# A change to a kernel

A Trainium2 kernel in Tile for eight cores. Each change is traced through the code before it is run; then its result is given, and at the end why.

## The inputs

From the reference program:

~~~python
kernel_name = 'mk_hybrid_d1_jaxref_r8_488964'
~~~

The reference program's inputs, by name, type and shape, before any split over the cores:

~~~text
L0_attn_a_x: bfloat16 [8, 256, 128]
L0_attn_a_Wq: bfloat16 [128, 128]
L0_attn_a_Wk: bfloat16 [128, 128]
L0_attn_a_Wv: bfloat16 [128, 128]
L0_attn_a_Wo: bfloat16 [128, 128]
L0_attn_a_bo: bfloat16 [128]
L0_attn_b_Wqkv: bfloat16 [384, 128]
L0_attn_b_bqkv: bfloat16 [384]
L0_attn_b_Wo: bfloat16 [128, 128]
L0_attn_b_bo: bfloat16 [128]
L0_ffn_router_w: bfloat16 [16, 128]
L0_ffn_bias: bfloat16 [16]
L0_ffn_gate_w: bfloat16 [16, 128, 128]
L0_ffn_up_w: bfloat16 [16, 128, 128]
L0_ffn_down_w: bfloat16 [16, 128, 128]
L0_ffn_sh_gate_w: bfloat16 [128, 256]
L0_ffn_sh_up_w: bfloat16 [128, 256]
L0_ffn_sh_down_w: bfloat16 [256, 128]
~~~

## The kernel

This version passes the check below.

~~~python
import numpy as np
import concourse.bass as bass
import concourse.tile as tile
from concourse import mybir
from concourse.kernels.custom_comms.mesh import tile_mesh_allgather_device
F32 = mybir.dt.float32
BF = mybir.dt.bfloat16
HF = mybir.dt.float16
ALU = mybir.AluOpType
ACT = mybir.ActivationFunctionType
AX = mybir.AxisListType
ET = mybir.EngineType
EXPS = "natural_log_exp_and_others"
SILUS = "silu_and_others"
ATT_ORDER = (
    "pq:2 pk:3 q0v k0a k2v k3a k1a p1_2:4|p1_3:5 pv:6 rr2 q1a q3a rr3 p1_1:7|p1_0:3 vba p1_13:4 rr1 q2a "
    "rr0 p1_4:5|p1_6:6 rr6 mt00:2 ma00w rr4 p1_7:7|p1_5:3 rr7 p2_1:6|p1_12:2 p2_3:5 ex1 rr5 p2_2:7 ex3 "
    "rr12 p1_10:6 ex2 mt10:3 rr13 ma10w p2_0:5|p1_9:2 rr10 mt30:7 ex0 ma30h p2_5:4|p1_11:3 rr9 ex5 "
    "p2_7:5|p1_8:6 p2_13:7 rr11 ex7 ex13 rr8 p2_4:2|p1_14:4 ex4 p2_12:5|p1_15:3 rr14 mt20:7 ex12 p2_6:6 "
    "ma20w rr15 ex6 p2_8:2|p2_10:4 mt31:5 ex8 ma31h ex10 p2_9:7|p2_11:3 ex9 p2_14:6|p2_15:2 av6 av7 ex11 "
    "av2 av0 av10 av1 ex14 av4 av5 av9 av12 av3 ex15 av13 av11 av8 av14 av15 "
).split()
WARM1 = 0
WARM2 = 0
LAST_DOWN = 6
MOE_ORDER = (
    "pl:1 h3:2 tanh h8:3 sc s2 h7:4 silu3 prA h5:5 prB red silu7 h2:6 mx1 h1:7 mx0 sk1 silu8 u7:1 sk0 e1 "
    "u2:2 e0 wv1 silu2 u5:4 wv0 tt7 h0:3 silu1 h4:6 rec silu0 u8:1 c41 c40 tt2 silu4 pcT:7 u0:3 cT tt8 "
    "h6:6 silu5 cbm7:2,7 tt0 u3:1 cb7 u1:5 tt5 silu6 cbm1:3,2 g27p cb8 tt1 u6:6 u4:4 cb2 tt3 g28p "
    "cbm5:7,5 cb1 tt4 cbm3:2,1 cb5 d7 g22v g21p cb6 d0 tt6 d2 cb3 d8 g25v cb4 g26p g23v d1 d5 g24v d3 d4 "
    "d6 "
).split()
def input_shard_spec():
    return {"L0_attn_a_x": (("core_a", "core_b", "hbm"), None, None)}
def _consts():
    import ml_dtypes
    p = np.arange(128)
    ident = np.eye(128, dtype=np.float32)
    causal = (np.arange(64)[None, :] >= (p % 64)[:, None]).astype(np.float32)
    blk = np.zeros((128, 16, 9), np.float32)
    blk[p, p // 8, :] = 1.0
    sel = (np.arange(16)[None, :] == (p % 32)[:, None]).astype(np.float32)
    hm = (((p // 8) % 4)[:, None] == np.arange(4)[None, :]).astype(np.float32)
    er = ((p % 32)[:, None] == (8 * ((np.arange(4) + 1) % 4))[None, :]).astype(np.float32)
    bfc = np.concatenate([ident, causal, blk.reshape(128, 144), sel], axis=1).astype(ml_dtypes.bfloat16)
    fc = np.concatenate([hm, hm / np.sqrt(8.0), er], axis=1).astype(np.float32)
    return bfc, fc
def kernel(tc, ins, outs):
    nc = tc.nc
    out = outs[0]
    V, S, G, T = nc.vector, nc.scalar, nc.gpsimd, nc.tensor
    bfc_np, fc_np = _consts()
    bfc_d = nc.inline_tensor(bfc_np, name="bfc")
    fc_d = nc.inline_tensor(fc_np, name="fcst")
    with tc.sbuf_pool(name="w", bufs=1) as wp, tc.sbuf_pool(name="act", bufs=1) as ap, tc.sbuf_pool(
        name="roll", bufs=4
    ) as rp, tc.psum_pool(name="ps", bufs=1) as pp:
        every = wp.tile([128, 8, 256], BF, name="every")
        res = pp.tile([128, 512], F32, tag="res", name="res")
        def bank(i, name, dt=F32):
            return pp.tile([128, 512 if dt == F32 else 1024], dt, tag=f"b{i}", name=name)
        dma = nc.sync.dma_start
        x0 = wp.tile([128, 2, 128], BF, name="x0")
        dma(x0[:], ins["L0_attn_a_x"][0].rearrange("(p c) d -> p c d", c=2))
        wa = wp.tile([128, 4, 128], BF, name="wa")
        bfc = wp.tile([128, 352], BF, name="bfc_s")
        dma(bfc[:], bfc_d[:])
        for i, k in ((1, "Wk"), (0, "Wq"), (2, "Wv"), (3, "Wo")):
            dma(wa[:, i, :], ins["L0_attn_a_" + k][:, :])
        ident = bfc[:, 0:128]
        causal = bfc[:, 128:192]
        blk = bfc[:, 192:336]
        sel = bfc[:, 336:352]
        fcst = wp.tile([128, 12], F32, name="fcst_s")
        dma(fcst[:], fc_d[:])
        hm = fcst[:, 0:4]
        hms = fcst[:, 4:8]
        er = fcst[:, 8:12]
        bo = wp.tile([1, 2, 128], BF, name="bo_s")
        dma(bo[:, 0, :], ins["L0_attn_a_bo"][:].unsqueeze(0))
        rw = wp.tile([16, 128], BF, name="rw")
        dma(rw[:], ins["L0_ffn_router_w"][:, :])
        rb = wp.tile([128, 16], BF, name="rb")
        dma(rb[:], ins["L0_ffn_bias"][:].unsqueeze(0).to_broadcast([128, 16]))
        gw = wp.tile([128, 18, 128], BF, name="gw")
        uw = wp.tile([128, 18, 128], BF, name="uw")
        dw = wp.tile([128, 18, 128], BF, name="dw")
        for t, k in ((gw, "sh_gate_w"), (uw, "sh_up_w")):
            dma(t[:, 0:2, :].rearrange("p e f -> p (e f)"), ins["L0_ffn_" + k][:, :])
        dma(dw[:, 0:2, :], ins["L0_ffn_sh_down_w"].rearrange("(e d) f -> d e f", e=2))
        wb = wp.tile([128, 4, 128], BF, name="wb")
        bqb = wp.tile([128, 4], BF, name="bqb")
        def experts(hf):
            for t, k in ((gw, "gate_w"), (uw, "up_w"), (dw, "down_w")):
                dma(t[:, 2 + 8 * hf : 10 + 8 * hf, :], ins["L0_ffn_" + k][8 * hf : 8 * hf + 8].rearrange("e d f -> d e f"))
        experts(0)
        wqkv = ins["L0_attn_b_Wqkv"].rearrange("(h c d) i -> c h d i", h=16, c=3, d=8)
        bqkv = ins["L0_attn_b_bqkv"].rearrange("(h c d) -> c h d", h=16, c=3, d=8)
        for c in range(3):
            dma(wb[:, c, :], wqkv[c])
            dma(bqb[:, c : c + 1], bqkv[c].unsqueeze(2))
        dma(wb[:, 3, :], ins["L0_attn_b_Wo"][:, :])
        experts(1)
        dma(bo[:, 1, :], ins["L0_attn_b_bo"][:].unsqueeze(0))
        with tc.manual_schedule(engines={ET.PE, ET.Activation, ET.DVE, ET.Pool}):
            S.preload_act_table_set(EXPS)
            zer = wp.tile([128, 256], HF, name="zer")
            G.memset(zer[:], 0.0)
            eps = wp.tile([128, 1], F32, name="eps")
            G.memset(eps[:], 1e-5)
            one1 = wp.tile([1, 128], BF, name="one1")
            G.memset(one1[:], 1.0)
            va = wp.tile([128, 2, 16, 9], HF, name="va")
            G.memset(va[:], 1.0)
            identh = wp.tile([128, 128], HF, name="identh")
            vb = wp.tile([128, 2, 16, 9], HF, name="vb")
            Mj = [wp.tile([128, 2, 128], HF, name=f"M{j}") for j in range(4)]
            rt = {}
            junk = {}
            def warm_bank(i):
                junk[0] = bank(i, "junk")
            def warm(n, w=256):
                for _ in range(n):
                    T.matmul(junk[0][:, 0:w], zer[:, 0:128], zer[:, 0:w], start=True, stop=True, skip_group_check=True)
            def late_memsets():
                G.memset(vb[:], 1.0)
                for j in range(4):
                    G.memset(Mj[j][:], 0.0)
                for tag in "bd":
                    rt[tag] = dict(
                        gs=ap.tile([128, 2, 8], F32, name="gs" + tag),
                        c4=ap.tile([128, 2, 4, 32], HF, name="c4" + tag),
                        sm=ap.tile([128, 2, 17], F32, name="smk" + tag),
                        sc=ap.tile([128, 2, 17], F32, name="sc" + tag),
                    )
                    G.memset(rt[tag]["gs"][:], -1e30)
                    G.memset(rt[tag]["c4"][:], 0.0)
                    G.memset(rt[tag]["sm"][:], 1e30)
                    G.memset(rt[tag]["sc"][:], 2e-20)
            def layernorm(x, tag, banks, jb, natural=False, mid=None, post=None, fill=(0, 0, 0)):
                st = ap.tile([128, 2, 6], F32, name="st" + tag)
                mv = ap.tile([128, 2, 2], F32, name="mv" + tag)
                rs = ap.tile([128, 2], F32, name="rs" + tag)
                xc = ap.tile([128, 2, 128], HF, name="xc" + tag)
                xn = ap.tile([128, 2, 128], HF, name="xn" + tag)
                xT = ap.tile([128, 256], HF, name="xT" + tag)
                warm_bank(jb)
                for c in range(2):
                    V.bn_stats(st[:, c, :], x[c])
                for c in range(2):
                    V.bn_aggr(mv[:, c, :], st[:, c, :])
                S.activation(rs[:], mv[:, :, 1], ACT.Ln, bias=eps[:])
                S.activation(rs[:], rs[:], ACT.Exp, scale=-0.5)
                if post is not None:
                    post()
                for c in range(2):
                    V.tensor_scalar(xc[:, c, :], x[c], mv[:, c, 0:1], None, op0=ALU.subtract)
                if mid is not None:
                    mid()
                warm(fill[0])
                pt = [bank(banks[c], f"xt{c}", HF) for c in range(2)]
                for c in range(2):
                    V.tensor_scalar(xn[:, c, :], xc[:, c, :], rs[:, c : c + 1], None, op0=ALU.mult)
                    T.transpose(pt[c][:, 0:128], xn[:, c, :], identh[:])
                    warm(fill[1 + c])
                for c in range(2):
                    dst = xT[:].rearrange("p (t c) -> p c t", c=2)[:, c, :] if natural else xT[:, c * 128 : c * 128 + 128]
                    V.tensor_copy(dst, pt[c][:, 0:128])
                return xT
            resc = [res[:, 0:128], res[:, 128:256]]
            waT = wp.tile([128, 512], BF, name="waT")
            warm_bank(7)
            warm(8)
            pw = bank(1, "pw", BF)
            def wa_t(i):
                T.transpose(pw[:, i * 128 : i * 128 + 128], wa[:, i, :], ident)
            def a_mid():
                G.tensor_copy(identh[:], ident)
                wa_t(1)
                wa_t(0)
                S.copy(waT[:, 0:256], pw[:, 0:256])
            xT = layernorm([x0[:, 0, :], x0[:, 1, :]], "a", (2, 3), 7, natural=True, mid=a_mid, fill=(2, 0, 1))
            wa_t(2)
            T.matmul(res[:, 0:256], ident, x0[:].rearrange("p c d -> p (c d)"), start=True, stop=False, skip_group_check=True)
            S.copy(waT[:, 256:384], pw[:, 256:384])
            pk, pq, pvv = bank(4, "pk"), bank(5, "pq"), bank(6, "pv")
            T.matmul(pk[:, 0:256], waT[:, 128:256], xT[:], start=True, stop=True)
            T.matmul(pq[:, 0:256], waT[:, 0:128], xT[:], start=True, stop=True)
            for c in range(2):
                T.matmul(pvv[:, c * 128 : c * 128 + 128], xT[:, c * 128 : c * 128 + 128], waT[:, 256:384], start=True, stop=True)
            wa_t(3)
            T.matmul(
                res[:, 0:256].rearrange("p (c d) -> p c d", c=2),
                one1[:],
                bo[:, 0:1, :].to_broadcast([1, 2, 128]),
                start=False,
                stop=False,
                skip_group_check=True,
            )
            warm(4)
            rk = ap.tile([128, 256], HF, name="rk")
            ek = ap.tile([128, 256], HF, name="ek")
            mq = ap.tile([128, 256], HF, name="mq")
            eq = ap.tile([128, 256], HF, name="eq")
            kT = ap.tile([128, 256], HF, name="kTa")
            qT = ap.tile([128, 256], HF, name="qTa")
            ktok = ap.tile([128, 2, 128], HF, name="ktok")
            km = ap.tile([128, 4, 256], HF, name="km")
            S.activation(rk[:], pk[:, 0:256], ACT.Relu, scale=-1.0)
            V.tensor_scalar(mq[:], pq[:, 0:256], 0.0, None, op0=ALU.min)
            S.activation(ek[:], rk[:], ACT.Exp, scale=-1.0)
            S.activation(eq[:], mq[:], ACT.Exp)
            V.scalar_tensor_tensor(kT[:], pk[:, 0:256], 0.0, ek[:], op0=ALU.max, op1=ALU.add)
            V.scalar_tensor_tensor(qT[:], pq[:, 0:256], 0.0, eq[:], op0=ALU.max, op1=ALU.add)
            S.copy(waT[:, 384:512], pw[:, 384:512])
            S.activation(km[:, 3, :], kT[:], ACT.Identity, scale=hm[:, 3:4])
            for j in range(3):
                V.tensor_scalar(km[:, j, :], kT[:], hm[:, j : j + 1], None, op0=ALU.mult)
            pkt = bank(2, "pkt", HF)
            for c in range(2):
                T.transpose(pkt[:, c * 128 : c * 128 + 128], kT[:, c * 128 : c * 128 + 128], identh[:])
            warm(2)
            S.copy(ktok[:].rearrange("p c d -> p (c d)"), pkt[:, 0:256])
            S.copy(va[:, :, :, 0:8], pvv[:, 0:256].rearrange("p (c h d) -> p c h d", c=2, d=8))
            sbt = (3, 4, 5, 1)
            sbanks = [bank(sbt[b], f"sb{b}") for b in range(4)]
            sm = [ap.tile([128, 8, 64], HF, name=f"sm{b}") for b in range(4)]
            def scores(c):
                for j in (0, 1, 3, 2):
                    for par in range(2):
                        t0 = c * 128 + par * 64
                        for b in (3, 0, 2, 1):
                            T.matmul(
                                sbanks[b][64 * par : 64 * par + 64, (c * 4 + j) * 64 : (c * 4 + j) * 64 + 64],
                                km[32 * b : 32 * b + 32, j, t0 : t0 + 64],
                                qT[32 * b : 32 * b + 32, t0 : t0 + 64],
                                start=True,
                                stop=True,
                            )
            scores(0)
            scores(1)
            pst = bank(6, "pst")
            va2 = va[:].rearrange("p c h e -> p c (h e)")
            T.matmul(pst[:, 0:144], ktok[0:64, 0, :], va2[0:64, 0, :], start=True, stop=True)
            T.matmul(pst[:, 144:288], ktok[:, 0, :], va2[:, 0, :], start=True, stop=True)
            T.matmul(pst[:, 288:432], ktok[:, 0, :], va2[:, 0, :], start=True, stop=False)
            T.matmul(pst[:, 288:432], ktok[0:64, 1, :], va2[0:64, 1, :], start=False, stop=True)
            stt = ap.tile([128, 3, 144], HF, name="stt")
            smr = ap.tile([128, 4, 8, 64], HF, name="smr")
            cm4 = causal.unsqueeze(1).to_broadcast([128, 4, 64])
            def sbv(b, c):
                return sbanks[b][:, c * 256 : c * 256 + 256].rearrange("p (j e) -> p j e", j=4)
            def sbcopy(b, c):
                S.copy(smr[:, b, 4 * c : 4 * c + 4, :], sbv(b, c))
            def mask(eng, b, c, raw):
                src = smr[:, b, 4 * c : 4 * c + 4, :] if raw else sbv(b, c)
                eng.tensor_tensor(sm[b][:, 4 * c : 4 * c + 4, :], src, cm4, op=ALU.mult)
            def rows_of(par):
                return slice(64 * par, 64 * par + 64)
            def inter(c, par):
                T.matmul(
                    pav[c][par][rows_of(par), 0:144],
                    qT[:, c * 128 + par * 64 : c * 128 + par * 64 + 64],
                    stt[:, c * 2 + par - 1, :],
                    start=False,
                    stop=True,
                    skip_group_check=True,
                )
            def av_heads(b, c, first):
                for j in range(4):
                    h = 4 * b + j
                    for par in range(2):
                        T.matmul(
                            pav[c][par][rows_of(par), h * 9 : h * 9 + 9],
                            sm[b][rows_of(par), c * 4 + j, :],
                            va[rows_of(par), c, h, :],
                            start=(first and j == 0),
                            stop=True,
                            skip_group_check=True,
                        )
            for c in range(2):
                sbcopy(3, c)
                sbcopy(2, c)
                sbcopy(1, c)
                mask(V, 0, c, False)
                mask(G, 3, c, True)
                mask(V, 2, c, True)
                mask(V, 1, c, True)
                if c == 0:
                    V.tensor_tensor(
                        stt[:],
                        pst[:, 0:432].rearrange("p (c e) -> p c e", c=3),
                        blk.unsqueeze(1).to_broadcast([128, 3, 144]),
                        op=ALU.mult,
                    )
            den = ap.tile([128, 2, 16], F32, name="den")
            oa = ap.tile([128, 2, 16, 8], HF, name="oa")
            oT = ap.tile([128, 256], HF, name="oTa")
            pav = []
            pvs = []
            ot = []
            for c in range(2):
                pav.append([bank((2, 3)[c], f"pav{c}0"), bank((7, 5)[c], f"pav{c}1")])
                pv = [pav[c][par][:, 0:144].rearrange("p (h e) -> p h e", h=16) for par in range(2)]
                for b in (0, 2, 1, 3):
                    av_heads(b, c, b == 0)
                if c == 0:
                    inter(0, 1)
                    warm_bank(6)
                else:
                    inter(1, 0)
                    inter(1, 1)
                warm(1)
                pvs.append(pv)
            wbT = wp.tile([128, 512], BF, name="wbT")
            rwT = wp.tile([128, 16], BF, name="rwT")
            pwb = bank(1, "wtb", BF)
            for i in range(4):
                T.transpose(pwb[:, i * 128 : i * 128 + 128], wb[:, i, :], ident)
            T.transpose(pwb[:, 512:528], rw[:], ident[0:16, 0:16])
            for c in range(2):
                for par in range(2):
                    r = rows_of(par)
                    V.tensor_scalar(den[r, c, :], pvs[c][par][r, :, 8], 1e-5, None, op0=ALU.add)
            for c in range(2):
                V.reciprocal(den[:, c, :], den[:, c, :])
            for c in range(2):
                for par in range(2):
                    r = rows_of(par)
                    V.tensor_tensor(
                        oa[r, c], pvs[c][par][r, :, 0:8], den[r, c, :].unsqueeze(2).to_broadcast([64, 16, 8]), op=ALU.mult
                    )
            late_memsets()
            rb2 = wp.tile([128, 2, 16], F32, name="rb2")
            for c in range(2):
                G.tensor_scalar(rb2[:, c, :], rb[:], 2.0, 3.0, op0=ALU.mult, op1=ALU.add)
            for c in range(2):
                ot.append(bank((1, 2)[c], f"ot{c}", HF))
                T.transpose(ot[c][:, 0:128], oa[:, c].rearrange("p h d -> p (h d)"), identh[:])
                V.tensor_copy(oT[:, c * 128 : c * 128 + 128], ot[c][:, 0:128])
                warm(2)
            S.copy(wbT[:], pwb[:, 0:512])
            S.copy(rwT[:], pwb[:, 512:528])
            oTc = oT[:].rearrange("p (t c) -> p c t", c=2)
            for c in range(2):
                T.matmul(resc[c], oTc[:, c, :], waT[:, 384:512], start=False, stop=True, skip_group_check=True)
            bq32 = wp.tile([128, 4], F32, name="bq32")
            bqh = wp.tile([128, 8], F32, name="bqh")
            G.tensor_copy(bq32[:, 0:3], bqb[:, 0:3])
            for j in range(4):
                G.tensor_tensor(bqh[:, j : j + 1], bq32[:, 0:1], hms[:, j : j + 1], op=ALU.mult)
                G.tensor_tensor(bqh[:, 4 + j : 5 + j], bq32[:, 1:2], hm[:, j : j + 1], op=ALU.mult)
                G.tensor_tensor(bqh[:, 4 + j : 5 + j], bqh[:, 4 + j : 5 + j], er[:, j : j + 1], op=ALU.add)
            def moe(tag, mid, fill):
                R = rt[tag]
                xT = layernorm(resc, "m" + tag, (6, 7), 5, mid=mid, post=lambda: S.preload_act_table_set(SILUS), fill=fill)
                ph, pu, aa, gg, gc = {}, {}, {}, {}, {}
                def h_mm(i, bk):
                    ph[i] = bank(bk[0], "ph")
                    for k in range(2):
                        T.matmul(ph[i][:, k * 256 : k * 256 + 256], gw[:, 2 * i + k, :], xT[:], start=True, stop=True)
                def u_mm(i, bk):
                    pu[i] = bank(bk[0], "pu")
                    for k in range(2):
                        T.matmul(pu[i][:, k * 256 : k * 256 + 256], uw[:, 2 * i + k, :], xT[:], start=True, stop=True)
                def silu(i):
                    aa[i] = rp.tile([128, 512], HF, name="a_silu", bufs=9)
                    S.activation(aa[i][:], ph[i][:], ACT.Silu)
                def tt(i):
                    gg[i] = rp.tile([128, 512], HF, name="g_act", bufs=9)
                    V.tensor_tensor(gg[i][:], aa[i][:], pu[i][:], op=ALU.mult)
                pcb, cb = {}, {}
                def cb_mm(i0, bk):
                    for i in (i0, i0 + 1):
                        pcb[i] = bank(bk[i - i0], "pcb")
                    for k in range(2):
                        for i in (i0, i0 + 1):
                            b = (i - 1) % 4
                            e = 2 * i + k - 2
                            T.matmul(
                                pcb[i][:, k * 256 : k * 256 + 256],
                                sel[32 * b : 32 * b + 32, e : e + 1].to_broadcast([32, 128]),
                                cT[32 * b : 32 * b + 32, :],
                                start=True,
                                stop=True,
                            )
                def cb_copy(i):
                    cb[i] = rp.tile([128, 512], HF, name="cb", bufs=8)
                    S.copy(cb[i][:], pcb[i][:])
                def g2(i, eng):
                    gc[i] = rp.tile([128, 512], HF, name="g2", bufs=8)
                    eng.tensor_tensor(gc[i][:], gg[i][:], cb[i][:], op=ALU.mult)
                def down(i):
                    g = gg[i] if i == 0 else gc[i]
                    for k in range(2):
                        for c in range(2):
                            T.matmul(
                                resc[c],
                                g[:, k * 256 + c * 128 : k * 256 + c * 128 + 128],
                                dw[:, 2 * i + k, :],
                                start=False,
                                stop=(i == LAST_DOWN and k == 1),
                                skip_group_check=True,
                            )
                gs, c4, smk, sc = R["gs"], R["c4"], R["sm"], R["sc"]
                th = ap.tile([128, 2, 16], F32, name="th" + tag)
                s2 = ap.tile([128, 8, 2, 4], F32, name="s2" + tag)
                prs = ap.tile([128, 8, 6], F32, name="prs" + tag)
                m8 = ap.tile([128, 2, 8], F32, name="m8" + tag)
                e8 = ap.tile([128, 2, 8], F32, name="e8" + tag)
                wv = ap.tile([128, 2, 17], F32, name="wv" + tag)
                ws = ap.tile([128, 2], F32, name="ws" + tag)
                cT = ap.tile([128, 256], HF, name="cT" + tag)
                def routing(step):
                    if step == "s2":
                        V.tensor_tensor(
                            s2[:],
                            th[:].rearrange("p c (g a) -> p (c g) a", a=4).unsqueeze(2).to_broadcast([128, 8, 2, 4]),
                            rb2[:].rearrange("p c (g a) -> p (c g) a", a=4).unsqueeze(2).to_broadcast([128, 8, 2, 4]),
                            op=ALU.add,
                        )
                    elif step in ("prA", "prB"):
                        s2f = s2[:].rearrange("p g r a -> p g (r a)")
                        lo, w, sh = (0, 4, 1) if step == "prA" else (4, 2, 2)
                        V.tensor_tensor(prs[:, :, lo : lo + w], s2f[:, :, 0:w], s2f[:, :, sh : sh + w], op=ALU.add)
                    elif step == "red":
                        V.tensor_reduce(gs[:, :, 0:4], prs[:].rearrange("p (c g) s -> p c g s", c=2), axis=AX.X, op=ALU.max)
                    elif step == "rec":
                        V.reciprocal(ws[:], ws[:])
                    else:
                        c = int(step[-1])
                        step = step[:-1]
                        if step == "mx":
                            V.max(m8[:, c, :], gs[:, c, :])
                        elif step == "sk":
                            V.scalar_tensor_tensor(
                                smk[:, c, 0:16].rearrange("p (g a) -> p g a", a=4),
                                gs[:, c, 0:4].unsqueeze(2).to_broadcast([128, 4, 4]),
                                m8[:, c, 1:2],
                                s2[:, 4 * c : 4 * c + 4, 0, :],
                                op0=ALU.is_ge,
                                op1=ALU.mult,
                            )
                        elif step == "e":
                            V.max(e8[:, c, :], smk[:, c, 0:16])
                        elif step == "wv":
                            V.scalar_tensor_tensor(
                                wv[:, c, :],
                                smk[:, c, :],
                                e8[:, c, 3:4],
                                sc[:, c, :],
                                op0=ALU.is_ge,
                                op1=ALU.mult,
                                accum_out=ws[:, c : c + 1],
                            )
                        else:
                            V.tensor_scalar(
                                c4[:, c, :, 0:16],
                                wv[:, c, 0:16].unsqueeze(1).to_broadcast([128, 4, 16]),
                                ws[:, c : c + 1],
                                2.5,
                                op0=ALU.mult,
                                op1=ALU.mult,
                            )
                for item in MOE_ORDER:
                    name, _, bk = item.partition(":")
                    bk = [int(x) for x in bk.split(",")] if bk else []
                    if name == "pl":
                        pl = bank(bk[0], "pl")
                        for c in range(2):
                            T.matmul(pl[:, c * 16 : c * 16 + 16], xT[:, c * 128 : c * 128 + 128], rwT[:], start=True, stop=True)
                    elif name == "tanh":
                        S.activation(th[:], pl[:, 0:32].rearrange("p (c e) -> p c e", c=2), ACT.Tanh, scale=0.5)
                    elif name == "sc":
                        S.activation(sc[:, :, 0:16], th[:], ACT.Identity, bias=1.0)
                    elif name == "pcT":
                        pc = bank(bk[0], "pc", HF)
                        for c in range(2):
                            T.transpose(pc[:, c * 128 : c * 128 + 128], c4[:, c, :, :].rearrange("p b e -> p (b e)"), identh[:])
                    elif name == "cT":
                        S.copy(cT[:], pc[:, 0:256])
                    elif name.startswith("cbm"):
                        cb_mm(int(name[3:]), bk)
                    elif name.startswith("cb"):
                        cb_copy(int(name[2:]))
                    elif name.startswith("silu"):
                        silu(int(name[4:]))
                    elif name.startswith("tt"):
                        tt(int(name[2:]))
                    elif name.startswith("g2"):
                        g2(int(name[2]), G if name[3] == "p" else V)
                    elif name[0] == "h":
                        h_mm(int(name[1:]), bk)
                    elif name[0] == "u":
                        u_mm(int(name[1:]), bk)
                    elif name[0] == "d":
                        down(int(name[1:]))
                    else:
                        routing(name)
                if tag == "b":
                    S.preload_act_table_set(EXPS)
            moe("b", None, (6, 1, 1))
            xT = layernorm(resc, "c", (6, 7), 5, fill=(6, 1, 1))
            T.matmul(
                res[:, 0:256].rearrange("p (c d) -> p c d", c=2),
                one1[:],
                bo[:, 1:2, :].to_broadcast([1, 2, 128]),
                start=False,
                stop=False,
                skip_group_check=True,
            )
            kj = ap.tile([128, 4, 256], HF, name="kj")
            qj = ap.tile([128, 4, 256], HF, name="qj")
            q2 = ap.tile([128, 4, 256], HF, name="q2")
            pav = bank(1, "pavb")
            pb, pr, pms, cpt = {}, {}, {}, {}
            def evac(kind, j, act):
                src, dst, bcol, mk, hcol = (pb["pq"], qj, 0, hms, j) if kind == "q" else (pb["pk"], kj, 1, hm, 4 + j)
                if act:
                    S.activation(dst[:, j, :], src[:, 0:256], ACT.Identity, bias=bqh[:, hcol : hcol + 1], scale=mk[:, j : j + 1])
                else:
                    V.tensor_scalar(
                        dst[:, j, :], src[:, 0:256], mk[:, j : j + 1], bqh[:, hcol : hcol + 1], op0=ALU.mult, op1=ALU.add
                    )
            def score(kind, n, half):
                j, b = n // 4, n % 4
                rows = slice(32 * b, 32 * b + 32)
                t = pb[kind + str(n)]
                cols = slice(half * 256, half * 256 + 256)
                blk_ = slice(half * 128, half * 128 + 128)
                if kind == "p1_":
                    T.matmul(t[:, cols], qj[rows, j, blk_], kj[rows, j, :], start=True, stop=True)
                else:
                    T.matmul(t[:, cols], kj[rows, j, blk_], q2[rows, j, :], start=True, stop=True)
            def neg_max(n, raw):
                j, b = n // 4, n % 4
                col = 32 * b + 8 * ((j + 1) % 4)
                src = raw if raw is not None else pb["p1_" + str(n)][:].rearrange("p (c k) -> p c k", c=2)
                V.tensor_reduce(Mj[j][:, :, col], src, axis=AX.X, op=ALU.max, negate=True)
            def av_b(n):
                j, b = n // 4, n % 4
                h = 4 * b + j
                for c in range(2):
                    for kt in range(2):
                        T.matmul(
                            pav[:, c * 144 + h * 9 : c * 144 + h * 9 + 9],
                            pr[n][:, kt, c * 128 : c * 128 + 128],
                            vb[:, kt, h, :],
                            start=(kt == 0),
                            stop=(kt == 1),
                            skip_group_check=True,
                        )
            def keep_warm(w):
                if w:
                    T.matmul(res[:, 256 : 256 + w], zer[:, 0:128], zer[:, 0:w], start=False, stop=True, skip_group_check=True)
            def split(tok):
                m = 3 if tok[:3] in ("p1_", "p2_") else 2
                return tok[:m], tok[m:]
            for item in ATT_ORDER:
                toks = [x.partition(":") for x in item.split("|")]
                for tok, _, bk in toks:
                    if bk:
                        pb[tok] = bank(int(bk), tok, HF if tok[:2] == "mt" else F32)
                name = toks[0][0]
                head, arg = split(name)
                if name == "pq" or name == "pk":
                    lo = 0 if name == "pq" else 128
                    T.matmul(pb[name][:, 0:256], wbT[:, lo : lo + 128], xT[:], start=True, stop=True)
                elif name == "pv":
                    for c in range(2):
                        T.matmul(
                            pb["pv"][:, c * 128 : c * 128 + 128], xT[:, c * 128 : c * 128 + 128], wbT[:, 256:384], start=True, stop=True
                        )
                elif name[:2] == "vb":
                    vsrc = pb["pv"][:, 0:256].rearrange("p (c h d) -> p c h d", c=2, d=8)
                    (S.copy if name[2] == "a" else V.tensor_copy)(vb[:, :, :, 0:8], vsrc)
                elif name[0] in "kq" and name[1].isdigit():
                    evac(name[0], int(name[1]), name[2] == "a")
                elif head in ("p1_", "p2_"):
                    for half in range(2):
                        for tok, _, _ in toks:
                            hd, n = split(tok)
                            score(hd, int(n), half)
                    if head == "p1_":
                        keep_warm(WARM1)
                elif head == "cp":
                    n = int(arg)
                    cpt[n] = [rp.tile([128, 2, w], HF, name=f"cp{w}", bufs=3) for w in (256, 128, 64)]
                    S.copy(cpt[n][0][:], pb["p1_" + arg][:].rearrange("p (c k) -> p c k", c=2))
                elif head in ("po", "pp"):
                    a, o = cpt[int(arg)][0 if head == "po" else 1 :][:2]
                    w = 128 if head == "po" else 64
                    G.tensor_tensor(o[:], a[:, :, 0:w], a[:, :, w : 2 * w], op=ALU.max)
                elif head == "rr":
                    neg_max(int(arg), cpt[int(arg)][2][:] if int(arg) in cpt else None)
                elif head == "mt":
                    j = int(arg[0])
                    for c in range(2):
                        T.transpose(pb[name][:, c * 128 : c * 128 + 128], Mj[j][:, c, :], identh[:])
                elif head == "ma":
                    j = int(arg[0])
                    r = slice(0, 128) if arg[2] == "w" else slice(64 * int(arg[1]), 64 * int(arg[1]) + 64)
                    V.tensor_tensor(q2[r, j, :], qj[r, j, :], pb["mt" + arg[:2]][r, 0:256], op=ALU.add)
                elif head == "ex":
                    n = int(arg)
                    pr[n] = rp.tile([128, 2, 256], HF, name="pr", bufs=16)
                    S.activation(pr[n][:], pb["p2_" + arg][:].rearrange("p (k q) -> p k q", k=2), ACT.Exp)
                elif head == "av":
                    av_b(int(arg))
                    keep_warm(WARM2)
            rden = ap.tile([128, 2, 4, 4], F32, name="rden")
            ob = ap.tile([128, 2, 4, 4, 8], HF, name="ob")
            pv = pav[:, 0:288].rearrange("p (c b j e) -> p c b j e", c=2, b=4, j=4)
            for c in range(2):
                V.reciprocal(rden[:, c], pv[:, c, :, :, 8])
            for c in range(2):
                V.tensor_tensor(
                    ob[:, c],
                    pv[:, c, :, :, 0:8],
                    rden[:, c].unsqueeze(3).to_broadcast([128, 4, 4, 8]),
                    op=ALU.mult,
                )
            oT = ap.tile([128, 256], HF, name="oTb")
            ot = [bank(6 + c, f"otb{c}", HF) for c in range(2)]
            for c in range(2):
                T.transpose(ot[c][:, 0:128], ob[:, c].rearrange("p b j d -> p (b j d)"), identh[:])
                V.tensor_scalar(oT[:, c * 128 : c * 128 + 128], ot[c][:, 0:128], bq32[:, 2:3], None, op0=ALU.add)
                T.matmul(resc[c], oT[:, c * 128 : c * 128 + 128], wbT[:, 384:512], start=False, stop=True, skip_group_check=True)
            moe("d", None, (6, 1, 1))
            mine = ap.tile([128, 2, 128], BF, name="mine")
            V.tensor_copy(mine[:, 0, :], resc[0])
            S.copy(mine[:, 1, :], resc[1])
        tile_mesh_allgather_device(
            tc, every[:], mine[:].rearrange("p c d -> p (c d)"), "R p f -> S p R f", replica_groups=[list(range(8))]
        )
        nc.sync.dma_start(out.rearrange("r (p c) d -> p r (c d)", c=2), every[:])
~~~

## The check

Each version is built for the chip and then run in the instruction-level simulator with its race detector on. The run must end, and the outputs must be finite and agree with the reference within bounds. A version can fail by a data race, a semaphore race, a deadlock, NaN or inf, wrong values, a read of memory that it has not written, or a refusal by the build. The simulator fills memory that was never written with NaN and refuses most reads of bytes that still belong to an earlier tile. Tile gives a tile its slot at its first write; tiles of one tag take their slots in the order in which the code first writes them, while other ready work may be reordered; a deadlock over slots is found when the kernel is built.

## Change 1, to the kernel above

~~~diff
--- before.py
+++ after.py
@@ -89,17 +89,17 @@
             dma(t[:, 0:2, :].rearrange("p e f -> p (e f)"), ins["L0_ffn_" + k][:, :])
         dma(dw[:, 0:2, :], ins["L0_ffn_sh_down_w"].rearrange("(e d) f -> d e f", e=2))
         wb = wp.tile([128, 4, 128], BF, name="wb")
-        bqb = wp.tile([128, 4], BF, name="bqb")
         def experts(hf):
             for t, k in ((gw, "gate_w"), (uw, "up_w"), (dw, "down_w")):
                 dma(t[:, 2 + 8 * hf : 10 + 8 * hf, :], ins["L0_ffn_" + k][8 * hf : 8 * hf + 8].rearrange("e d f -> d e f"))
+        dma(wb[:, 0:3, :], ins["L0_attn_b_Wqkv"].rearrange("(t p) i -> p t i", p=128))
+        bqr = wp.tile([1, 384], BF, name="bqr")
+        dma(
+            bqr[:].rearrange("p (c h d) -> p c h d", c=3, h=16),
+            ins["L0_attn_b_bqkv"].rearrange("(h c d) -> c h d", h=16, c=3, d=8).unsqueeze(0),
+        )
+        dma(wb[:, 3, :], ins["L0_attn_b_Wo"][:, :])
         experts(0)
-        wqkv = ins["L0_attn_b_Wqkv"].rearrange("(h c d) i -> c h d i", h=16, c=3, d=8)
-        bqkv = ins["L0_attn_b_bqkv"].rearrange("(h c d) -> c h d", h=16, c=3, d=8)
-        for c in range(3):
-            dma(wb[:, c, :], wqkv[c])
-            dma(bqb[:, c : c + 1], bqkv[c].unsqueeze(2))
-        dma(wb[:, 3, :], ins["L0_attn_b_Wo"][:, :])
         experts(1)
         dma(bo[:, 1, :], ins["L0_attn_b_bo"][:].unsqueeze(0))
         with tc.manual_schedule(engines={ET.PE, ET.Activation, ET.DVE, ET.Pool}):
@@ -312,12 +312,24 @@
                     inter(1, 1)
                 warm(1)
                 pvs.append(pv)
-            wbT = wp.tile([128, 512], BF, name="wbT")
-            rwT = wp.tile([128, 16], BF, name="rwT")
-            pwb = bank(1, "wtb", BF)
-            for i in range(4):
-                T.transpose(pwb[:, i * 128 : i * 128 + 128], wb[:, i, :], ident)
-            T.transpose(pwb[:, 512:528], rw[:], ident[0:16, 0:16])
+                if c == 1:
+                    wbT = wp.tile([128, 512], BF, name="wbT")
+                    rwT = wp.tile([128, 16], BF, name="rwT")
+                    pwb = bank(4, "wtb", BF)
+                    for i in range(4):
+                        T.transpose(pwb[:, i * 128 : i * 128 + 128], wb[:, i, :], ident)
+                    T.transpose(pwb[:, 512:528], rw[:], ident[0:16, 0:16])
+                    pbq = bank(1, "pbq")
+                    for i in range(3):
+                        T.matmul(pbq[:, i : i + 1], bqr[:, i * 128 : i * 128 + 128], one1[:, 0:1], start=True, stop=True)
+                    bq32 = wp.tile([128, 3], F32, name="bq32")
+                    S.copy(
+                        wbT[:, 0:384].rearrange("p (c h d) -> p c h d", c=3, d=8),
+                        pwb[:, 0:384].rearrange("p (h c d) -> p c h d", c=3, d=8),
+                    )
+                    S.copy(wbT[:, 384:512], pwb[:, 384:512])
+                    S.copy(bq32[:, 0:3], pbq[:, 0:3])
+                    S.copy(rwT[:], pwb[:, 512:528])
             for c in range(2):
                 for par in range(2):
                     r = rows_of(par)
@@ -335,18 +347,14 @@
             for c in range(2):
                 G.tensor_scalar(rb2[:, c, :], rb[:], 2.0, 3.0, op0=ALU.mult, op1=ALU.add)
             for c in range(2):
-                ot.append(bank((1, 2)[c], f"ot{c}", HF))
+                ot.append(bank((2, 7)[c], f"ot{c}", HF))
                 T.transpose(ot[c][:, 0:128], oa[:, c].rearrange("p h d -> p (h d)"), identh[:])
                 V.tensor_copy(oT[:, c * 128 : c * 128 + 128], ot[c][:, 0:128])
                 warm(2)
-            S.copy(wbT[:], pwb[:, 0:512])
-            S.copy(rwT[:], pwb[:, 512:528])
             oTc = oT[:].rearrange("p (t c) -> p c t", c=2)
             for c in range(2):
                 T.matmul(resc[c], oTc[:, c, :], waT[:, 384:512], start=False, stop=True, skip_group_check=True)
-            bq32 = wp.tile([128, 4], F32, name="bq32")
             bqh = wp.tile([128, 8], F32, name="bqh")
-            G.tensor_copy(bq32[:, 0:3], bqb[:, 0:3])
             for j in range(4):
                 G.tensor_tensor(bqh[:, j : j + 1], bq32[:, 0:1], hms[:, j : j + 1], op=ALU.mult)
                 G.tensor_tensor(bqh[:, 4 + j : 5 + j], bq32[:, 1:2], hm[:, j : j + 1], op=ALU.mult)
~~~

### Trace

1. Hunks in the diff's order.
   - DMA prologue: `bqb`, `wqkv` and `bqkv` go. `wb[:, 0:3, :]` is filled by one DMA with rows split as `(t p)`. A new tile `bqr` [1, 384] BF takes the bias. The `Wo` load and both new loads now precede `experts(0)`.
   - Weight transposes: moved into the `c == 1` trip of the attention-value loop. `pwb` goes from tag b1 to b4. A new PSUM tile `pbq` on b1 gets three K=1 matmuls. `bq32` shrinks to [128, 3]. Four ACT copies now sit there, one of them permuting columns.
   - Output transposes: `ot` goes from banks (1, 2) to (2, 7). Two late ACT copies go.
   - `bq32`: the old allocation and the Pool copy from `bqb` go. The `bqh` loop stays.

2. Weight layout. Does the new `wb` still yield the columns that the later code expects? Old: partition h*8+d of `wb[:, c, :]` held row h*24 + c*8 + d, so column c*128 + h*8 + d of `wbT` was that row. New: `wb[p, t, :]` holds row t*128 + p, so after `T.transpose(pwb[:, i * 128 : ...], wb[:, i, :], ident)` column r of `pwb` is row r.
   - The copy reads `"p (h c d) -> p c h d"` with c=3, d=8, hence h=16, and writes `"p (c h d) -> p c h d"` with h = 384/24 = 16.
   - First element: c=0, h=0, d=0 maps 0 to 0. Middle: c=1, h=5, d=3 reads 120+8+3 = 131 and writes 128+40+3 = 171, which is the old column. Last: c=2, h=15, d=7 reads 360+16+7 = 383 and writes 256+120+7 = 383.
   - Row 131 straddles into t=1, p=3, which the second transpose covers. The layout is the same as before.

3. Block 3 holds `Wo`. `dma(wb[:, 3, :], ...)` writes it, the transpose at i=3 reads it, and `S.copy(wbT[:, 384:512], pwb[:, 384:512])` passes it on. Blocks 0:3 and 3 together fill all four blocks of `wb`, so no block is read unwritten.

4. Bias. The destination view of `bqr` is [1, 3, 16, 8] and the source, after `.unsqueeze(0)`, is [1, 3, 16, 8]. The last dim is contiguous on both sides (8 elements), and the partition comes from dim 0 alone. So `bqr[0, c*128 + h*8 + d]` is the bias of row h*24+c*8+d.
   - `T.matmul(pbq[:, i : i + 1], bqr[:, i * 128 : ...], one1[:, 0:1], ...)`: stationary [1, 128], moving [1, 1], output [128, 1] F32. Each value is a bf16 times 1.0, exact in fp32.
   - `one1` is written by `G.memset(one1[:], 1.0)` near the start; `bqr` by its DMA. Both operands are BF and both start at partition 0.

5. Do three `start=True` matmuls in one bank damage each other? The Trainium skill's PSUM page says that a first matmul clears the bits of the whole bank, not the data. Each column is complete after one matmul with `start=True, stop=True`, and no later matmul accumulates on it. Columns 0, 1, 2 therefore keep their data, and `S.copy(bq32[:, 0:3], pbq[:, 0:3])` reads exactly the three written columns over all 128 partitions.

6. Tag b4. Tenants in order: `pk`, then `sb1` (`sbt = (3, 4, 5, 1)`, index 1), then `pwb`. Readers of `sb1` are `sbcopy(1, c)` for c=0 and 1, both issued on ACT in the mask loop before the attention-value loop. `mask(V, 1, c, True)` reads `smr`, not the bank. The first transpose waits on those ACT copies; nothing after it is needed by them. The next b4 tenant is `h7:4` in the MoE order, after the `pwb` copies in code order.

7. Tag b1. Tenants: `pw`, `sb3`, `pbq`, then `pl:1`. `sb3` is read by `sbcopy(3, c)` on ACT, also earlier. `pw` was finished by `S.copy(waT[:, 384:512], ...)` before `sb3`. `pbq` is read once, by the ACT copy ahead of the MoE. No tenant is read after its successor begins.

8. Tags b2 and b7. c=0 gives `pav00` on b2 and `pav01` on b7. `ot[0]` on b2 needs all `pav00` readers done: the `den` writes and `oa` multiplies on DVE, all coded above the `ot` loop. `ot[1]` on b7 replaces `pav01`, read by the same loops at c=0. The c=1 accumulators are on b3 and b5, which `ot` does not touch. `warm(2)` writes `junk`, still the b6 tile of `warm_bank(6)`. The next layernorm takes b5 for junk and (6, 7) for its transposes; `ot[1]` has been read by `V.tensor_copy` before that.

9. Could the queues wait in a ring? PE: c=1 value matmuls, `inter`, `warm(1)`, transposes, bias matmuls, then `ot`. ACT: `sbcopy`s, then the four new copies, which need PE and, behind it, the sync DMAs. DVE: masks, `den`, `oa`, needing nothing of the new ACT copies. Pool: `late_memsets`, `rb2`, then `bqh`, which waits for ACT's `bq32`. ACT's new copies need nothing from Pool that is later than the `G.memset` of `one1` and the masks of bank 3. The edges run one way, so there is no cycle.

10. ACT reading b4 while PE still writes it: the copies are coded after all five transposes, and within a tensor same-bank pairs of two engines are serialised. The later bias matmuls write another bank, b1, and their reader follows all three.

11. Operand rules. The permuted copy has a partition dim plus three free dims, as does the existing `S.copy(va[:, :, :, 0:8], ...)`. Reading bf16 from PSUM on ACT is legal at 2-byte alignment; writes go to SBUF. The `rw` transpose writes 16 bf16 elements from column 512, an even count at byte 1024. `pwb` is 1024 bf16, one 2 KiB bank.

12. `bq32` with three columns: reads are `0:1`, `1:2` in the `bqh` loop and `2:3` in the second attention's `oT`. Column 3 was never used. Its writer changes from Pool to ACT; the tracked tile dependency covers the Pool reads and the late DVE read. No remaining line names `bqb`, `wqkv` or `bqkv`. `wbT`, `rwT` and `bq32` are bound in the c=1 trip, which always runs. Space grows by one 768-byte row.

13. Weighing: no fault was found. The riskiest new access is the permuted read of `pwb[:, 0:384]`, closed by `"p (h c d) -> p c h d"` matching the plain row order of the new load; next is `ot` on b7, closed by the DVE reads of `pav01` ahead of it. The forecast is that the version builds, runs to the end and agrees with the reference; what doubt remains lies in the four-dim bias DMA and the builder's handling of it.

Verdict before the run: it passes the check (chance of passing: 92 in 100).

### Result

The version passed the check.

## Why change 1 passed

A near version deadlocked:

~~~text
concourse.bass_interp.DeadlockException: Deadlock detected!
Tile pbq_385 (needed by I-386, InstMatmult from kernel.py::324) is waiting for a slot of tag 'b1' of pool 'ps' (bufs=1); all of that tag's slots are held by wtbX_379.
If the tiles on a line above must be live at the same time, raise bufs= for their tag or give some of them another tag.
Core 0, ins I-387, InstMatmult from kernel.py::324 deadlocked waiting for instruction I-386, InstMatmult from kernel.py::324 to start in instruction I-387
Core 0, ins I-388, InstMatmult from kernel.py::324 deadlocked waiting for instruction I-386, InstMatmult from kernel.py::324 to start in instruction I-388
[cut]
~~~

From that version to this one:

~~~diff
--- before.py
+++ after.py
@@ -313,8 +313,8 @@
                 warm(1)
                 pvs.append(pv)
-                if c == 0:
+                if c == 1:
                     wbT = wp.tile([128, 512], BF, name="wbT")
                     rwT = wp.tile([128, 16], BF, name="rwT")
-                    pwb = bank(1, "wtbX", BF)
+                    pwb = bank(4, "wtb", BF)
                     for i in range(4):
                         T.transpose(pwb[:, i * 128 : i * 128 + 128], wb[:, i, :], ident)
@@ -348,5 +348,5 @@
                 G.tensor_scalar(rb2[:, c, :], rb[:], 2.0, 3.0, op0=ALU.mult, op1=ALU.add)
             for c in range(2):
-                ot.append(bank((4, 2)[c], f"ot{c}", HF))
+                ot.append(bank((2, 7)[c], f"ot{c}", HF))
                 T.transpose(ot[c][:, 0:128], oa[:, c].rearrange("p h d -> p (h d)"), identh[:])
                 V.tensor_copy(oT[:, c * 128 : c * 128 + 128], ot[c][:, 0:128])
~~~

The easiest place to break is the ACT order inside the moved block. `S.copy(bq32[:, 0:3], pbq[:, 0:3])` stands before `S.copy(rwT[:], pwb[:, 512:528])`, so `pwb` still has a reader after the first reader of `pbq`. Both tiles must therefore be live together. The passing version allows this with `pwb = bank(4, "wtb", BF)` beside `pbq = bank(1, "pbq")`: two tags, each with one buffer.

The near version had `bank(1, "wtbX", BF)`. Its message says `pbq_385`, needed by I-386, waits for tag `b1`, held by `wtbX_379`. The rest of the ring comes from the code: `wtbX` is freed only after its last reader, the `rwT` copy; on ACT's in-order queue that copy stands behind the `bq32` copy; the `bq32` copy needs the `pbq` matmuls; and those need the slot. I-387 and I-388 are likely the second and third bias matmuls.

The deciding rule is in the message and the kernel's `bufs=1`: tiles that must live together need a higher `bufs=` for their tag or, at `bufs=1`, different tags. The trip change to `c == 1` and the `ot` banks do not make that ring; each alone is not run. In the kernel before the change, no `pbq` stood between `pwb` and its copies.

On a chip. No chip run of this version is shown, and a pass in the simulator leaves that open.

The trace in hindsight. The forecast was right, but only partly for the deciding reason. Steps 6 and 7 together decide it: `pwb` is on b4 and `pbq` on b1, each with its own earlier and later tenants. Step 9 concludes correctly that "The edges run one way", yet it never sets out that the `rwT` copy follows the `bq32` copy on ACT, which makes the separate tags necessary. Step 13 names the permuted read and `ot` on b7 as the riskiest instead.

Step 12 is false in "Space grows by one 768-byte row": `bqr` adds 768 bytes, `bqb` gives back 8 and `bq32` 4, so 756 before padding. The other index, bank and tenant counts recount correctly. The pass settles the doubt about the four-dim bias DMA for the build and the simulator only.

To carry over. When a change adds a PSUM tile among the transposes and copies of another, list the readers of both in their engine's order: if the older tile is read after the newer one's first read on one engine whose order `tc.manual_schedule` fixes, they need different tags at `bufs=1`.
